# A change to a kernel

A Trainium2 kernel in Tile. Each change is traced through the code before it is run; then its result is given, and at the end why.

## The inputs

From the reference program:

~~~python
kernel_name = 'mk_conv_preact_d4_conv_nchw1024_54e504'
~~~

The reference program's inputs, by name, type and shape:

~~~text
x: float32 [1, 1024, 64, 64]
L0_conv_log_A: float32 [64]
L0_conv_dt_w: float32 [1, 64]
L0_conv_dt_b: float32 [1]
L0_conv_ln_w: float32 [64, 64]
L0_conv_ln_b: float32 [64, 64]
L1_conv_weight: float32 [1024, 1024]
L1_conv_bias: float32 [1024, 1]
L2_conv_in_proj_w: float32 [3072, 1024]
L2_conv_in_proj_b: float32 [3072]
L2_conv_dw_w: float32 [1024, 1, 3]
L2_conv_dw_b: float32 [1024]
L2_conv_dbc_w: float32 [34, 1024]
L2_conv_dbc_b: float32 [34]
L2_conv_A_log: float32 [2, 8]
L2_conv_Dparam: float32 [2]
L2_conv_mobius: float32 [2, 4]
L2_conv_out_proj_w: float32 [1024, 1024]
L2_conv_out_proj_b: float32 [1024]
L3_conv_weight: float32 [1024, 1024]
L3_conv_bias: float32 [1024, 1]
~~~

## The kernel

This version passes the check below. Parts that the changes do not touch are left out, as marked.

~~~python
from contextlib import ExitStack
import numpy as np
import concourse.bass as bass
import concourse.tile as tile
from concourse import mybir
from concourse._compat import with_exitstack
F32 = mybir.dt.float32
BF16 = mybir.dt.bfloat16
I32 = mybir.dt.int32
AF = mybir.ActivationFunctionType
ALU = mybir.AluOpType
AX = mybir.AxisListType
PSUM = bass.MemoryType.PSUM
DRAM = bass.MemoryType.DRAM
P = 128
C = 1024
HW = 64
N = HW * HW
CT = C // P
NB = 8
FB = N // NB
TPB = FB // P
NT = N // P
R = FB // HW
# ... lines 25 to 29 left out
LT = LC - S
NK = -(-N // LT)
# ... lines 32 to 36 left out
W1, WX, WR, WG, WO, W3 = range(6)
NW = 3
KH = CT // 2
OG = 2
NG = KH // OG
NP = NB // 2
QB = FB // 2
# ... lines 44 to 48 left out
HN = N // 2
T0 = HN // P
TR = HW // 2
TW = HW // T0
CH = 2
NPIECE = T0 // 4
_PAR = [("b1", CT), ("bin", OI), ("dww", 3 * CT), ("dwb", CT), ("bout", CT), ("b3", CT),
        ("logA", 2), ("lnw", NT), ("lnb", NT), ("dtw", T0), ("dtb", 1),
        ("Alog", S), ("D", 1), ("mob", 4 * HEADS), ("dbcb", HEADS * NF)]
_CST = [("ident", P), ("fold", LC), ("same", P), ("upto", LC), ("far", LC), ("eye", LC), ("eye8", S),
        ("spec", NF2), ("from", 1), ("to", NK), ("group", P), ("row", P),
        ("gx", NT), ("gy", NT), ("flip", 7)]
def _columns(spec):
    at, out = 0, {}
# ... lines 63 to 69 left out
def tile_net(ctx: ExitStack, tc: tile.TileContext, x, par_d, cst_d, w_d, w2_d, dbcw_d, out):
    nc = tc.nc
    const = ctx.enter_context(tc.tile_pool(name="const", bufs=1))
    psum = ctx.enter_context(tc.tile_pool(name="psum", bufs=2, space=PSUM))
    gemm = [None]
    def ps_tp(name):
        return psum.tile([P, FB], F32, tag="tp", name=name)
    dram = ctx.enter_context(tc.tile_pool(name="dram", bufs=1, space=DRAM))
    def ps_tile(tag, bufs, name):
        pool = psum if tag == "tp" else phase[0]
        return pool.tile([P, FB], F32, tag=tag, bufs=bufs, name=name)
    x0_d, x1_d, x2_d = (dram.tile([C, N], F32, name=f"x{i}_d") for i in range(3))
    s_d = [[[dram.tile([P, KH * OG * P], F32, name=f"s{m}_{g}_{i}_d") for i in range(4)]
            for g in range(NG)] for m in range(NW)]
    s2_d = {m: dram.tile([7, 7, P, 2 * QO], F32, name=f"s2_{m}_d") for m in (WG, WO, W3)}
    res_d = dram.tile([C, N], F32, name="res_d")
    tok_d = dram.tile([HEADS * N + NSPEC, DH + NF2], F32, name="tok_d")
    y_d = dram.tile([HEADS * N + P * NK, DH], F32, name="y_d")
# ... lines 88 to 93 left out
    def pcol(name, i, rows=P):
        at = PAR[name].start + i
        return par[:rows, at : at + 1]
    X = [None] * NB
    places = [2, 3, 0, 1]
    def load(nb, d):
        at = places.pop(0)
        places.append(at)
        X[nb] = image[:, :, at * FB : (at + 1) * FB]
        nc.sync.dma_start(X[nb], d[:, nb * FB : (nb + 1) * FB].rearrange("(ct p) n -> p ct n", p=P))
    def save(nb, d):
        nc.scalar.dma_start(d[:, nb * FB : (nb + 1) * FB].rearrange("(ct p) n -> p ct n", p=P), X[nb])
    small = ctx.enter_context(tc.tile_pool(name="small", bufs=2))
    images = ExitStack()
    xpool = images.enter_context(tc.tile_pool(name="xres", bufs=1))
    image = xpool.tile([P, CT, HN], F32, name="image")
    E_ = mybir.EngineType
    stats = const.tile([P, CT, NB, 6], F32, name="stats")
# ... lines 112 to 116 left out
    def finish_of(steps):
        while True:
            try:
                next(steps)
            except StopIteration as stop:
                return stop.value
    def rsqrt(v, n, name, rows=P):
        r = small.tile([P, CT], F32, tag="rs_r", name=f"{name}_r")[:rows, :n]
        t = small.tile([P, CT], F32, tag="rs_t", name=f"{name}_t")[:rows, :n]
# ... lines 126 to 132 left out
    def moments(name, ct0=0, n=CT):
        mv = small.tile([P, 2, CT], F32, tag="gn_mv", name=f"{name}_mv")
# ... lines 135 to 139 left out
    def norm_steps(name, mean, var, n=CT, layernorm=False):
        def tile_(what):
            return small.tile([P, CT], F32, tag=f"gn_{what}", name=f"{name}_{what}")[:, :n]
# ... lines 143 to 152 left out
        v, bias = tile_("v"), tile_("bias")
# ... lines 154 to 161 left out
        nc.vector.scalar_tensor_tensor(bias, centre, -1.0, scale, ALU.mult, ALU.mult)
        return scale, bias
    src = const.tile([P, NK], I32, name="src")
    dst_ = const.tile([P, NK], I32, name="dst")
    nc.vector.tensor_copy(src, cst[:, CST["from"]].to_broadcast([P, NK]))
    nc.vector.tensor_copy(dst_, cst[:, CST["to"]])
    diag = const.tile([P, LC], F32, name="diag")
    nc.vector.tensor_scalar(diag, cst[:, CST["eye"]], pcol("D", 0), None, ALU.mult)
    with tc.tile_pool(name="spec", bufs=1) as sp:
# ... lines 171 to 227 left out
    def sort_work():
        eng, bits = nc.vector, 7
        flip = cst[: HEADS * NT, CST["flip"]]
        def compare(t, new, bit):
# ... lines 232 to 234 left out
            rows, _, w = t.shape
# ... lines 236 to 256 left out
        def turn_over(t, new):
            rows, _, w = t.shape
# ... lines 259 to 263 left out
            nc.scalar.copy(new.rearrange("p c w -> p (c w)"), pt[:w, : 2 * rows])
# ... lines 265 to 294 left out
        for h in range(HEADS):
            r0, full = h * LC + S, (NK - 1) * LT
            perm = perm_d[h * N : (h + 1) * N]
            for idx in (src, dst_):
                nc.gpsimd.dma_start(idx[r0 : r0 + LT, : NK - 1],
                                  perm[:full].rearrange("(k r) o -> r (k o)", r=LT))
                nc.gpsimd.dma_start(idx[r0 : r0 + N - full, NK - 1 :], perm[full:])
    coming = [None]
    def sort_on(quiet, n=2):
        for _ in range(n):
            was = coming[0]
            if was is None or (was == "compare" and not quiet):
                return
            coming[0] = next(order, None)
            if "turn" in (was, coming[0]):
                return
    def pause(n, first=None):
        yield first
        for _ in range(n - 1):
            yield
    def sum_weights(m, pool, dma, parts=2, lag=(0, 0)):
        half = KH * OG * P // parts
        for g, at in ((g, slice(i * half, (i + 1) * half)) for g in range(NG) for i in range(parts)):
            def t(name, src=None):
                w = pool.tile([P, half], F32, tag=f"s_{name}", name=f"s{m}_{g}_{name}_{at.start}", bufs=1)
                if src is not None:
# ... lines 321 to 333 left out
    def sum_weights2(m, pool, dma, width=P, lag=(0, 0)):
# ... lines 335 to 337 left out
        for c in range(2 * QO // width):
            at = slice(c * width, (c + 1) * width)
            w = pool.tile([P, 7, 4, width], F32, tag="s2", name=f"s2_{m}_{c}", bufs=1)
# ... lines 341 to 359 left out
    mean0 = const.tile([P, CT], F32, name="mean0")
    sum0 = const.tile([P, CT, 2 * NPIECE], F32, name="sum0")
    sq0 = const.tile([P, CT, 2 * NPIECE], F32, name="sq0")
    with tc.issue_after(exp_ln.ins), tc.tile_pool(name="l0x", bufs=2) as lx, \
            tc.tile_pool(name="l0x2", bufs=1) as lx2, \
            tc.tile_pool(name="wsum0", bufs=1, side="right") as wsum0, \
            tc.tile_pool(name="l0", bufs=2) as l0, tc.tile_pool(name="ps0", bufs=2, space=PSUM) as ps0, \
            tc.manual_schedule(engines={E_.DVE, E_.Activation, E_.Pool, E_.PE, E_.SP}):
        NU, NI = CT // CH * 2, CT // CH * 2 * NPIECE
# ... lines 369 to 390 left out
        for t in range(T0):
            nc.gpsimd.tensor_scalar(dtm[:, t, :], cst[:, CST["row"]], pcol("dtw", t), None, ALU.mult)
# ... lines 393 to 395 left out
        nmean0 = l0.tile([P, CT], F32, name="nmean0", bufs=1)
        make_scores()
        def unit_stats(u, some):
            c, h = divmod(u, 2)
            for j in some:
                k, i = divmod(j, 4)
                nc.vector.bn_stats(stats[:, c * CH + k, 4 * h + i, :], half(u)[:, k, i * FB : (i + 1) * FB])
# ... lines 403 to 410 left out
        def normalize(n):
            u, j = divmod(n, 4)
            q, k = divmod(j, CH)
            scale, bias = norms[u // 2]
            xn[n] = l0.tile([P, 2, TR, HW // 4], F32, tag=f"xn{k}", name=f"xn{n}")
            part = half(u)[:, k, :].rearrange("p (r a g w) -> p a g r w", r=TR, a=2, g=2)[:, q]
            nc.scalar.activation(xn[n], part, AF.Identity, bias=bias[:, k : k + 1], scale=scale[:, k : k + 1])
# ... lines 418 to 420 left out
        def turn_in(i, share):
            u, g = divmod(i, NPIECE)
            XT[i] = l0.tile([P, 4, CH * P], F32, tag="xt", name=f"xt{i}", bufs=10)
            for b in range(2):
                pt = ps_tp(f"xpt{i}_{b}")
# ... lines 426 to 430 left out
                for j in range(2):
                    at = (u % 2) * T0 + 4 * g + 2 * b + j
                    to, ps = XT[i][:, 2 * b + j, :], pt[:, j * CH * P : (j + 1) * CH * P]
                    if 2 * b + j in share:
                        nc.vector.tensor_scalar(to, ps, pcol("lnw", at), pcol("lnb", at), ALU.mult, ALU.add)
                    else:
                        nc.scalar.activation(to, ps, AF.Identity, bias=pcol("lnb", at), scale=pcol("lnw", at))
        def row_dt(i):
            u, g = divmod(i, NPIECE)
            if g == 0:
                PD[u] = ps0.tile([P, FB], F32, tag="pd", name=f"pd{u}")
# ... lines 442 to 444 left out
        def decay(u, step):
            if step == 0:
# ... lines 447 to 450 left out
                nc.scalar.activation(e, v, AF.Abs, bias=pcol("dtb", 0))
                nc.scalar.activation(e, e, AF.Exp, scale=-1.0)
                nc.scalar.activation(m, v, AF.Relu, bias=pcol("dtb", 0))
                nc.scalar.activation(e, e, AF.Ln, bias=1.0)
# ... lines 455 to 457 left out
            else:
                A[u] = ps0.tile([P, FB], F32, tag="a", name=f"a{u}")
# ... lines 460 to 473 left out
        def turn_back(i):
            PB[i] = []
            for k in range(CH):
                pb = ps0.tile([P, 4, P], F32, tag="pb", name=f"pb{i}_{k}")
                for j in range(4):
                    nc.tensor.transpose(pb[:, j, :], XT[i][:, j, k * P : (k + 1) * P], ident)
                PB[i].append(pb)
        def add_up(i):
            u, g = divmod(i, NPIECE)
            c, h = divmod(u, 2)
            for k in range(CH):
                part = half(u)[:, k, :].rearrange("p (r g q j) -> p g r q j", r=TR, g=4, q=4)[:, g]
                at = h * NPIECE + g
                ps = PB[i][k].rearrange("p j (r q) -> p r q j", r=TR)
                nc.vector.scalar_tensor_tensor(part, ps, 1.0, part, ALU.mult, ALU.add,
                                               accum_out=sum0[:, c * CH + k, at : at + 1])
        def squares(u, j, g=None):
# ... lines 491 to 493 left out
            junk = l0.tile([P, HN // 2], BF16, tag="junk", name=f"junk{u}_{j}_{g}", bufs=1)
            if g is None:
                part, at = half(u)[:, k, q * HN // 2 : (q + 1) * HN // 2], h * NPIECE + q
            else:
                part = half(u)[:, k, :].rearrange("p (r w) -> p r w", r=TR)[:, :, 16 * g : 16 * g + 16]
                at = h * NPIECE + g
                junk = junk[:, :FB].rearrange("p (r w) -> p r w", r=TR)
            nc.scalar.activation(junk, part, AF.Square, bias=nmean0[:, ct : ct + 1], accum_out=sq0[:, ct, at : at + 1])
        sums = (None for m in (W1, WX) for _ in sum_weights(m, wsum0, nc.gpsimd, lag=(1, 0)))
# ... lines 503 to 534 left out
        chain = iter(())
        for i in range(NI):
# ... lines 537 to 566 left out
            next(chain, None)
# ... lines 568 to 576 left out
            next(sums, None)
        for _ in sums:
# ... lines 579 to 582 left out
        mean1 = const.tile([P, CT], F32, name="mean1")
        var1 = const.tile([P, CT], F32, name="var1")
        off = l0.tile([P, CT], F32, name="off", bufs=1)
# ... lines 586 to 591 left out
    for nb in range(NB // 2, NB):
        X[nb] = image[:, :, (nb - NB // 2) * FB : (nb - NB // 2 + 1) * FB]
    one_step = ExitStack()
    wpool = one_step.enter_context(tc.tile_pool(name="wts", bufs=5, reuse_waits="tile"))
    gemm.append(one_step.enter_context(tc.tile_pool(name="gemm", bufs=2, space=PSUM)))
    bpool = one_step.enter_context(tc.tile_pool(name="bsets", bufs=KH, reuse_waits="tile"))
    turn_ = [0]
    def b_tile(name, k, pair):
        return bpool.tile([P, FB], F32, tag=name, name=f"{name}_{pair}_{k}")
    def b_sets(B, make, first=False, eng=None):
        def plain(name, row, col):
            B[name] = []
            for k in range(KH):
                t = b_tile(name, k, B["name"])
                make(t, row * KH + k, col)
                B[name].append(t)
        def comb(name, one, two, ks, eng):
            if name not in B:
                B[name] = [b_tile(name, k, B["name"]) for k in range(KH)]
            for k in ks:
                eng.tensor_tensor(B[name][k], B[one][k], B[two][k], ALU.subtract)
        slow = nc.vector if first else eng or nc.gpsimd
        plain("b21", 1, 0)
        yield
        plain("b11", 0, 0)
        yield
        plain("b22", 1, 1)
        yield
        plain("t1", 0, 1)
        comb("t1", "t1", "b11", range(KH), nc.vector)
        yield
        comb("t2", "b22", "t1", range(KH), slow)
        yield
        for name, one, two in (("t3", "t2", "b11"), ("t4", "b21", "t2")):
            for ks in ((0, 1), (2, 3)):
                comb(name, one, two, ks, eng or nc.gpsimd)
                yield
    def weights(m, g, i):
        w = wpool.tile([P, KH, OG * P], F32, tag="w", name=f"w{m}_{g}_{i}")
        d = w_d[m, g, (0, 1, 3)[i]] if i < 3 else s_d[m][g][i - 3]
        with tc.issue_after(last_keep.ins):
            nc.sync.dma_start(w, d.rearrange("p (k o) -> p k o", k=KH))
        return w
    def multiply(m, B, put, add, fine=False):
        for g in range(NG):
            one, two = ("A", "B") if turn_[0] == 0 else ("B", "A")
            turn_[0] ^= 1
            def banks(tag, what):
                return [gemm[-1].tile([P, FB], F32, tag=tag, name=f"mm{what}_{m}_{B['name']}_{g}_{i}")
                        for i in range(OG)]
            def product(to, i, name, fresh):
                w = weights(m, g, i)
                for o in range(OG):
                    for k in range(KH):
                        nc.tensor.matmul(to[o], w[:, k, o * P : (o + 1) * P], B[name][k],
                                         start=(fresh and k == 0), stop=(k == KH - 1),
                                         skip_group_check=True)
                    if fine and o == 0:
                        yield True
            def out(fn, row, col, ps):
                for o in range(OG):
                    fn(row * KH + g * OG + o, col, ps[o])
            b = banks(two, 2)
            yield from product(b, 1, "b21", True)
            out(put, 0, 0, b)
            yield
            a = banks(one, 1)
            yield from product(a, 0, "b11", True)
            out(add, 0, 0, a)
            yield
            b = banks(two, 3)
            yield from product(b, 6, "b22", True)
            out(put, 0, 1, b)
            yield
            yield from product(a, 4, "t2", False)
            out(put, 1, 0, a)
            yield
            b = banks(two, 7)
            yield from product(b, 5, "t3", True)
            out(put, 1, 1, b)
            yield
            yield from product(a, 3, "t1", False)
            out(add, 0, 1, a)
            out(add, 1, 1, a)
            yield
# ... lines 677 to 683 stand in the diff
                if before is not None:
                    before(pairs[i])
# ... lines 686 to 694 stand in the diff
            left = 7 * NG * len(mats)
            for m in mats:
                for half in multiply(m, B, lambda o, c, ps: put(m, o, 2 * pair + c, ps),
                                     lambda o, c, ps: add(m, o, 2 * pair + c, ps), fine):
                    if half:
                        yield True
                        continue
                    if tell:
                        yield False
                    left -= 1
                    next(steps if left < 5 else late, None)
# ... lines 706 to 712 stand in the diff
            sc, bi = scale[:, ct : ct + 1], bias[:, ct : ct + 1]
            nc.scalar.activation(t, X[nb][:, ct, :], AF.Identity, bias=bi, scale=sc)
        return make
    def pointwise(name, m, bias_name, order, src, dst):
        norm = finish_of(norm_steps(f"gn{name}", mean1, var1))
        def before(pair):
            for nb in (2 * pair, 2 * pair + 1):
                if X[nb] is None:
                    load(nb, src)
        def put(m, o, nb, ps):
            part = X[nb][:, o, :]
            nc.vector.scalar_tensor_tensor(part, ps, pcol(bias_name, o), part, ALU.add, ALU.add)
        def add(m, o, nb, ps):
            part = X[nb][:, o, :]
            nc.vector.tensor_tensor(part, ps, part, ALU.add)
            take_stats(nb, o)
        def after(pair):
            for nb in (2 * pair, 2 * pair + 1):
                save(nb, dst)
        yield from run(order, [m], normed(norm), put, add, before, after)
    sum_pool = tc.tile_pool(name="sums", bufs=1, side="right")
    sum1 = sum_pool.__enter__()
    def forget(pairs):
        for pair in pairs:
            X[2 * pair] = X[2 * pair + 1] = None
    EARLY, LATE = [0, 1], [2, 3]
    forget(EARLY)
    order = sort_work()
    coming[0] = next(order)
    sums = (busy for f in (sum_weights(WR, sum1, nc.scalar, lag=(1, 1)),
                               sum_weights2(WG, sum1, nc.scalar, lag=(1, 1))) for busy in f)
    with tc.manual_schedule(engines={E_.DVE, E_.PE, E_.Pool, E_.Activation}):
        for i, _ in enumerate(pointwise("l1", W1, "b1", [3, 2] + EARLY, x0_d, x1_d)):
            busy = next(sums, None) if i % 14 < 13 else None
            sort_on(not busy and 3 < i % 14 < 13)
        for _ in sums:
            pass
    sum_pool.__exit__(None, None, None)
    norm2 = group_norm("gn2")
    def before2(pair):
# ... lines 753 to 758 stand in the diff
        both = pa.tile([P, CT, NV], F32, name="both", bufs=1)
        row = pa2.tile([P, 2 * TPB + 1, HEADS, NF2], F32, name="row", bufs=1)
        carry = pa.tile([P, CT, 2], F32, name="carry", bufs=1)
        end = pa.tile([P, CT], F32, name="end", bufs=1)
        xs, done, accs = {}, {}, {}
        dbcb = par[:, PAR["dbcb"]]
        def tok_rows(t0, q, n, c0, h):
            return tok_d[h * N + t0 : h * N + t0 + q * P, c0 : c0 + n].rearrange("(q p) c -> p q c", p=P)
        def conv(o, nb):
            side = nb % 2
            xo = xs[o]
            n = f"{o}_{nb}"
            cv = psa.tile([P, FB], F32, tag="cv", name=f"cvp{n}", bufs=2)
            if side == 1:
                nc.vector.tensor_copy(carry[:, o, :], xo[:, 2 * FB :])
            at = side * FB
            nc.scalar.activation(cv, xo[:, at : at + FB], AF.Identity, bias=pcol("dwb", o),
                                 scale=pcol("dww", 3 * o))
            for t in (1, 2):
                nc.vector.scalar_tensor_tensor(cv, xo[:, at + t : at + t + FB], pcol("dww", 3 * o + t), cv,
                                               ALU.mult, ALU.add)
            if nb == NB - 1:
                e = end[:, o : o + 1]
                nc.vector.tensor_scalar(e, xo[:, 2 * FB : 2 * FB + 1], pcol("dww", 3 * o), pcol("dwb", o),
                                        ALU.mult, ALU.add)
                nc.vector.scalar_tensor_tensor(e, xo[:, 2 * FB + 1 :], pcol("dww", 3 * o + 1), e,
                                               ALU.mult, ALU.add)
            return o, nb, cv
        def turn(o, nb, cv):
            pair, side = divmod(nb, 2)
            h, c0 = o // KH, (o % KH) * P
            t0 = nb * FB - 1
            n = f"{o}_{nb}"
            xt = pa.tile([P, TPB, NV], F32, tag="xt", name=f"l2xt{n}", bufs=3)
            for q0 in (0, 2):
                pt = ps_tp(f"l2pt{n}_{q0}")[:, : 2 * NV]
                for q in range(2):
                    nc.tensor.matmul(pt[:, q * NV : (q + 1) * NV], cv[:, (q0 + q) * P : (q0 + q + 1) * P],
                                     both[:, o, :], start=True, stop=True)
                nc.scalar.copy(xt[:, q0 : q0 + 2, :].rearrange("p q c -> p (q c)"), pt)
            if pair not in accs:
                accs[pair] = pa.tile([P, 2 * TPB + 1, HEADS * NF], F32, tag="acc", name=f"acc{pair}", bufs=2)
            acc = accs[pair][:, side * TPB : (side + 1) * TPB, :]
            old = acc if nb in done else dbcb.unsqueeze(1).to_broadcast([P, TPB, HEADS * NF])
            done[nb] = True
            nc.gpsimd.tensor_tensor(acc, xt[:, :, P:], old, ALU.add)
            xt = xt[:, :, :P]
            if nb == 0:
                nc.sync.dma_start(tok_d[h * N : h * N + P - 1, c0 : c0 + P], xt[1:, 0, :])
                nc.sync.dma_start(tok_rows(t0 + P, TPB - 1, P, c0, h), xt[:, 1:, :])
            else:
                nc.sync.dma_start(tok_rows(t0, TPB, P, c0, h), xt)
        def put2a(m, o, nb, ps):
            pair, side = divmod(nb, 2)
            if side == 0:
                xs[o] = pa.tile([P, 2 + 2 * FB], F32, tag="xs", name=f"xs{o}_{pair}", bufs=4)
                if pair == 0:
                    nc.vector.memset(xs[o][:, :2], 0.0)
                else:
                    nc.vector.tensor_copy(xs[o][:, :2], carry[:, o, :])
            nc.scalar.copy(xs[o][:, 2 + side * FB : 2 + (side + 1) * FB], ps)
        CONVS = 2
        have, ready, due, due2, due3 = set(), [], [], [], []
        def add2a(m, o, nb, ps):
            pair, side = divmod(nb, 2)
            part = xs[o][:, 2 + side * FB : 2 + (side + 1) * FB]
            nc.vector.tensor_tensor(part, ps, part, ALU.add)
            nc.scalar.activation(part, part, AF.Silu, bias=pcol("bin", o))
            have.add((o, nb))
            if side == 0:
                ready.append((o, nb))
                if (o, nb + 1) in have:
                    ready.append((o, nb + 1))
            elif (o, nb - 1) in have:
                ready.append((o, nb))
        def follow():
# ... lines 835 to 838 left out
            due2[:] = []
            for o, nb, ps in made:
                cv = pa.tile([P, FB], F32, tag="cv", name=f"cv{o}_{nb}", bufs=4)
                nc.scalar.activation(cv, ps, AF.Silu)
                due2.append((o, nb, cv))
            due[:] = ready[:CONVS]
            del ready[:CONVS]
        def finish(pair):
            n = 2 * TPB
            yield
            acc = accs[pair].rearrange("p b (h f) -> p b h f", h=HEADS)
            if pair == NP - 1:
                nc.vector.memset(acc[:, n], 0.0)
                nc.scalar.activation(end, end, AF.Silu)
                pe = ps_tp("end_pt")
                nc.tensor.transpose(pe[:CT, :P], end, ident)
                et = pa.tile([CT, P], F32, name="end_t", bufs=1)
                nc.scalar.copy(et, pe[:CT, :P])
                for h in range(HEADS):
                    nc.sync.dma_start(tok_d[h * N + N - 1 : h * N + N, :DH].rearrange("a (b c) -> (a b) c", c=P),
                                      et[h * KH : (h + 1) * KH, :])
                pz = ps_tp("end_dbc")
                for o in range(CT):
                    nc.tensor.matmul(pz[:1, : HEADS * NF], end[:, o : o + 1], both[:, o, P:], start=(o == 0), stop=(o == CT - 1))
                nc.vector.tensor_tensor(accs[pair][:1, n], pz[:1, : HEADS * NF], dbcb[:1], ALU.add)
                n += 1
            def t(name):
                w = pa.tile([P, 2 * TPB + 1, HEADS], F32, tag=f"sp_{name}", name=f"sp_{name}{pair}", bufs=1)
                return w[:, :n]
            f = acc[:, :n]
            v, m, e, u, d = t("v"), t("m"), t("e"), t("u"), t("d")
            nc.vector.tensor_copy(v, f[:, :, :, 0])
            nc.vector.tensor_scalar(m, v, 0.0, None, ALU.max)
            nc.scalar.activation(e, v, AF.Abs)
            nc.scalar.activation(e, e, AF.Exp, scale=-1.0)
            nc.vector.tensor_scalar(u, e, 1.0, None, ALU.add)
            nc.vector.tensor_scalar(d, u, -1.0, None, ALU.add)
            nc.vector.tensor_tensor(d, e, d, ALU.subtract)
            nc.vector.reciprocal(v, u)
            nc.vector.tensor_tensor(d, d, v, ALU.mult)
            nc.scalar.activation(u, u, AF.Ln)
            nc.vector.tensor_tensor(u, u, d, ALU.add)
            nc.vector.tensor_tensor(u, u, m, ALU.add)
            nc.vector.tensor_copy(row[:, :n, :, HS], u)
            t0 = pair * 2 * FB - 1
            for h in range(HEADS):
                nc.vector.tensor_tensor(row[:, :n, h, h * S : (h + 1) * S], f[:, :, h, 1 : 1 + S],
                                        u[:, :, h].unsqueeze(2).to_broadcast([P, n, S]), ALU.mult)
                c0 = (2 * HEADS + h) * S
                nc.vector.tensor_copy(row[:, :n, h, c0 : c0 + S], f[:, :, h, 1 + S :])
                if pair == 0:
                    nc.sync.dma_start(tok_d[h * N : h * N + P - 1, DH:], row[1:, 0, h, :])
                    nc.sync.dma_start(tok_rows(t0 + P, 2 * TPB - 1, NF2, DH, h), row[:, 1 : 2 * TPB, h, :])
                else:
                    nc.sync.dma_start(tok_rows(t0, 2 * TPB, NF2, DH, h), row[:, : 2 * TPB, h, :])
                if n > 2 * TPB:
                    nc.sync.dma_start(tok_d[h * N + N - 1 : h * N + N, DH:], row[:1, 2 * TPB, h, :])
        forget(LATE)
        with tc.manual_schedule(engines={E_.DVE, E_.PE, E_.Pool, E_.Activation}):
            nc.sync.dma_start(both[:, :, P:], dbcw_d)
            nc.gpsimd.tensor_copy(both[:, :, :P], ident.unsqueeze(1).to_broadcast([P, CT, P]))
            nc.gpsimd.memset(row, 0.0)
            ends, i = iter(()), -1
            for half in run(EARLY + LATE, [WX], normed(norm2), put2a, add2a, before2,
                            last_eng=nc.vector, fine=True, tell=True):
                if half:
                    if due3:
                        turn(*due3.pop(0))
                elif half is False:
                    follow()
                if half is not None:
                    continue
                i += 1
                if i > 14 and i % 14 == 4:
                    ends = finish(i // 14 - 1)
                next(ends, None)
# ... lines 915 to 926 stand in the diff
        for g in (*G2, *B2[0], *B2[1]):
# ... lines 928 to 947 stand in the diff
            nc.gpsimd.indirect_dma_start(
                out=g[:, :], out_offset=None, in_=tok_d[:, :],
                in_offset=bass.IndirectOffsetOnAxis(ap=src[:, k : k + 1], axis=0),
            )
        def step_sums(k):
            steps_[k] = ds = pb.tile([P, LC], F32, tag="ds", name=f"ds{k}")
            nc.scalar.activation(ds, cst[:, CST["upto"]], AF.Identity, scale=rows[k][:, DH + HS : DH + HS + 1])
        def turn_rows(k):
            pr = ps_tp(f"pr{k}")
            R, BC, D = pr[:, :LC], pr[:BW, LC : LC + P + LC], pr[:, 2 * LC + P : 3 * LC + P]
            nc.tensor.matmul(BC, rows[k][:, DH + NF2 - BW :], turn, start=True, stop=True)
            nc.tensor.matmul(R, cst[:, CST["same"]], steps_.pop(k), start=True, stop=True)
            return R, BC, D
        def spread_decay(k, R, BC, D):
            bts, cd = B2[k % 2]
            cts = pb.tile([HS, LC], F32, tag="cts", name=f"cts{k}")
            nc.vector.tensor_copy(cts, BC[64 + 2 * HS : 64 + 3 * HS, P:])
            nc.vector.tensor_copy(bts[:HS], BC[64 : 64 + HS, :P])
            nc.gpsimd.tensor_tensor(cd[:HS], cts.unsqueeze(1).to_broadcast([HS, S, LC]),
                                    eye8.unsqueeze(2).to_broadcast([HS, S, LC]), ALU.mult)
            cj = pb.tile([P, 1], F32, tag="cj", name=f"cj{k}")
            nc.vector.scalar_tensor_tensor(D, R, 1.0, cst[:, CST["eye"]], ALU.mult, ALU.mult,
                                           accum_out=cj)
            nc.vector.scalar_tensor_tensor(D, R, cj, cst[:, CST["far"]], ALU.subtract, ALU.max)
            E = decay_[k] = pb.tile([P, S, LC], F32, tag="E", name=f"E{k}")
            nc.vector.tensor_tensor(E, D.unsqueeze(1).to_broadcast([P, S, LC]),
                                    negA.unsqueeze(2).to_broadcast([P, S, LC]), ALU.mult)
        def cross(k):
            bts, cd = B2[k % 2]
            pg = psb.tile([P, FB], F32, tag="g", name=f"pg{k}")
            nc.tensor.matmul(pg, bts, cd.rearrange("p s t -> p (s t)"), start=True, stop=True)
            return pg
        def weigh(k, pg):
            E = decay_.pop(k)
            Ef = E.rearrange("p s t -> p (s t)")
            nc.vector.tensor_tensor(Ef, Ef, pg, ALU.mult)
            K = pg[:, :LC]
            nc.vector.tensor_reduce(K, E.rearrange("p s t -> p t s"), AX.X, ALU.add)
            for h in range(HEADS):
                at = slice(h * LC, (h + 1) * LC)
                nc.vector.tensor_tensor(G2[k % 2][at, at], K[at], diag[at], ALU.add)
        def apply(k):
            py = psb.tile([P, FB], F32, tag="y", name=f"py{k}")
            nc.tensor.matmul(py, G2[k % 2], rows.pop(k)[:, :DH], start=True, stop=True)
            if k + 1 < NK:
                for h in range(HEADS):
                    nc.scalar.copy(rows[k + 1][h * LC : h * LC + S, :DH], py[h * LC : h * LC + S])
            y = pb.tile([P, DH], F32, tag="y", name=f"y{k}")
            nc.scalar.copy(y, py)
            return y
        def scatter(k, y):
            nc.gpsimd.indirect_dma_start(
# ... lines 1000 to 1018 stand in the diff
            for k in range(-1, NK + 1):
                upto = first + (k + 2) * (total - first) // (NK + 2)
                turned = turn_rows(k + 1) if k + 1 < NK else None
                if k > 0:
                    weigh(k - 1, pgs.pop(k - 1))
                if turned is not None:
                    spread_decay(k + 1, *turned)
                if k + 2 < NK:
                    step_sums(k + 2)
                next_units(upto)
                y = apply(k - 1) if k > 0 else None
                if 0 <= k < NK:
                    pgs[k] = cross(k)
                if k + 1 < NK:
                    nc.scalar.activation(decay_[k + 1], decay_[k + 1], AF.Exp)
                if y is not None:
                    scatter(k - 1, y)
                if 3 < k + 4 < NK:
                    gather(k + 4)
                next_units(upto)
                next(sums, None)
                if len(silus) > 4 or k > NK - 4:
                    activate(4)
            while given < total:
                next_units(total)
            next(units, None)
            while silus:
# ... lines 1046 to 1051 stand in the diff
    xq = ctx.enter_context(tc.tile_pool(name="xq", bufs=4, reuse_waits="tile"))
    bq = ctx.enter_context(tc.tile_pool(name="bq", bufs=13, reuse_waits="tile"))
    tq = ctx.enter_context(tc.tile_pool(name="tq", bufs=2, reuse_waits="tile"))
    yq = ctx.enter_context(tc.tile_pool(name="yq", bufs=2, reuse_waits="tile"))
    pq = ctx.enter_context(tc.tile_pool(name="pq", bufs=2, space=PSUM))
    JOB, HALVES = 49, {"C": (0, 0), "Q": (1, 1), "V": (1, 0)}
    def two_steps(jobs, norm, src_d):
        at = {}
        held = {}
        inner = {}
        bank = {}
        def then(slot, f):
            at.setdefault(slot, []).append(f)
        def tile_of(j, name):
            if (j, name) not in held:
                held[j, name] = bq.tile([P, KH, FB], F32, tag="b", name=f"q{name}_{jobs[j][1]}_{jobs[j][2]}")
            return held[j, name]
        def piece(t, row, col):
            return t[:, 2 * row : 2 * row + 2, col * QB : (col + 1) * QB]
        def rows_of(d, row, nb, k0=0, n=KH):
            r0 = (row * KH + k0) * P
            return d[r0 : r0 + n * P, nb * FB : (nb + 1) * FB].rearrange("(k p) n -> p k n", p=P)
        def fetch(d, pair, row, col, key):
            held[key] = t = xq.tile([P, KH, FB], F32, tag="x", name="x" + "_".join(map(str, key)))
            nc.scalar.dma_start(t, rows_of(d, row, 2 * pair + col))
        def less(eng, to, a, b):
            eng.tensor_tensor(to, a, b, ALU.subtract)
        def fill(j, name, row, col, k):
            ct = row * KH + k
            nc.scalar.activation(tile_of(j, name)[:, k], held[j, "x", name][:, k], AF.Identity,
                                 bias=norm[1][:, ct : ct + 1], scale=norm[0][:, ct : ct + 1])
        def comb(j, to, a, b, k):
            less(nc.vector, tile_of(j, to)[:, k], tile_of(j, a)[:, k], tile_of(j, b)[:, k])
        def inner_sum(j, name, i):
            if i == 0:
                for r in range(2):
                    for c in range(2):
                        inner[j, name, f"b{r + 1}{c + 1}"] = piece(tile_of(j, name), r, c)
            t = f"t{i + 1}"
            inner[j, name, t] = tq.tile([P, 2, QB], F32, tag=t, name=f"{t}_{name}_{jobs[j][1]}_{jobs[j][2]}")
            a, b = (("b12", "b11"), ("b22", "t1"), ("t2", "b11"), ("b21", "t2"))[i]
            less(nc.gpsimd, inner[j, name, t], inner[j, name, a], inner[j, name, b])
        def gate(j, name, row, col, k, step):
            m, pair = jobs[j][1:]
            c = tile_of(j, name)
            if step == 0:
                nc.scalar.activation(c[:, k], c[:, k], AF.Silu, bias=pcol("bin", (m - WX) * CT + row * KH + k))
                nc.scalar.activation(c[:, k], c[:, k], AF.Silu)
            elif step == 1:
                pt = ps_tp(f"ypt{pair}_{name}{k}")
                for q in range(TPB):
                    nc.tensor.transpose(pt[:, q * P : (q + 1) * P],
                                        held[j, "y", name][:, q, k * P : (k + 1) * P], ident)
                nc.vector.tensor_tensor(c[:, k], c[:, k], pt, ALU.mult)
            else:
                nc.gpsimd.dma_start(c[:, k : k + 2], rows_of(res_d, row, 2 * pair + col, k, 2), accum_op=ALU.add)
        def load_y(j, name, row, col):
            held[j, "y", name] = t = yq.tile([P, TPB, DH], F32, tag="y", name=f"yq{jobs[j][2]}_{name}")
            nb = 2 * jobs[j][2] + col
            nc.scalar.dma_start(t, y_d[row * N + nb * FB : row * N + (nb + 1) * FB, :].rearrange(
                "(q p) c -> p q c", p=P))
        def quarter_stats(t, row, nb, k):
            nc.vector.bn_stats(stats[:, row * KH + k, nb, :], t[:, k])
        def plan(j):
            kind, m, pair = jobs[j]
            s0 = j * JOB
            final = j == len(jobs) - 1
            order = ORDER_B if kind == "out" else ORDER_A
            def on(slot, f, *a):
                then(s0 + slot, lambda: f(*a))
            if kind != "out":
                for name, row, col, slot, when in (("b11", 0, 0, -25, -14), ("b12", 0, 1, -14, -3),
                                                   ("b21", 1, 0, -10, -1), ("b22", 1, 1, 1, 8)):
                    on(slot, fetch, src_d, pair, row, col, (j, "x", name))
                    for k in range(KH):
                        on(when + k, fill, j, name, row, col, k)
                late = [(1, "t1", "b12", "b11"), (9, "t2", "b22", "t1"), (13, "t3", "t2", "b11"), (27, "t4", "b21", "t2")]
# ... lines 1129 to 1180 left out
            for name, row, col, when in done:
                nb = 2 * pair + col
                if quick:
                    first = {"C": 8, "Q": 30, "V": 37, "Z": 48}[name] if kind == "last" else min(when.values()) - 12
                    on(first, fetch, src_d, pair, row, col, (j, "x", name))
                for k, slot in when.items():
                    o = row * KH + k
                    def one(name=name, nb=nb, row=row, k=k, o=o):
                        c = tile_of(j, name)[:, k]
                        if kind == "last":
                            x = held[j, "x", name][:, k]
                            nc.vector.scalar_tensor_tensor(c, c, pcol("b3", o), x, ALU.add, ALU.add)
                            return
                        nc.scalar.activation(c, c, AF.Silu, bias=pcol("bout", o))
# ... lines 1195 to 1198 left out
                    if kind == "last":
                        on(slot + (0 if final else 2), lambda name=name, nb=nb, k=k, o=o: (
                            nc.sync if final else nc.scalar).dma_start(
                                out[o * P : (o + 1) * P, nb * FB : (nb + 1) * FB], tile_of(j, name)[:, k]))
# ... lines 1203 to 1217 left out
        def emit(j, outer, kind, row, col, ps):
# ... lines 1219 to 1221 left out
            if outer in fresh:
                to = piece(tile_of(j, fresh[outer]), row, col)
                if kind == "put":
                    nc.scalar.copy(to, ps)
                else:
                    nc.vector.tensor_tensor(to, ps, to, ALU.add)
            elif kind == "put" and outer in ("P2", "P7"):
                to = piece(tile_of(j, "C" if outer == "P2" else "V"), row, col)
                nc.vector.tensor_tensor(to, ps, piece(tile_of(j, "Z"), row, col), ALU.add)
            else:
                to = piece(tile_of(j, {"P2": "C", "P6": "Z", "P7": "V", "P4": "V", "P3": "Z"}[outer]), row, col)
                nc.vector.tensor_tensor(to, ps, to, ALU.add)
        def product(j, outer, name):
            _, m, pair = jobs[j]
            (a, block), (b, operand) = SIDES[outer], SIDES[name]
            w = wq.tile([P, 2, QO], F32, tag="w", name=f"wq{m}_{pair}_{outer}{name}")
# ... lines 1238 to 1245 left out
            if new:
                bank[j, outer, tag] = pq.tile([P, OG, QB], F32, tag=tag, name=f"q{m}_{pair}_{outer}{name}")
            ps = bank[j, outer, tag]
            for o in range(OG):
                for k in range(2):
                    nc.tensor.matmul(ps[:, o, :], w[:, k, o * P : (o + 1) * P], rhs[:, k, :],
                                     start=(new and o == 0 and k == 0), stop=(k == 1), skip_group_check=True)
            for kind, row, col in {"P1": [("put", 0, 0)], "P2": [("add", 0, 0)], "P6": [("put", 1, 0)],
                                   "P7": [("put", 1, 1)], "P5": [("put", 0, 1), ("add", 1, 1)],
                                   "P4": [("add", 1, 0)], "P3": [("add", 0, 1)]}[name]:
                emit(j, outer, kind, row, col, ps)
# ... lines 1257 to 1259 left out
        for slot in range(min(at), max(max(at), end + 6) + 1):
# ... lines 1261 to 1269 left out
    with tc.manual_schedule(engines={E_.DVE, E_.PE, E_.Pool, E_.Activation}):
        two_steps([job for pair in range(NP) for job in (("gate", WG, pair), ("out", WO, pair))], norm2, x1_d)
    norm3 = group_norm("gn3")
    with tc.manual_schedule(engines={E_.DVE, E_.PE, E_.Pool, E_.Activation}):
        two_steps([("last", W3, pair) for pair in range(NP)], norm3, x2_d)
# ... lines 1275 to 1282 left out
def _constants():
# ... lines 1284 to 1290 left out
    c[:, CST["upto"]] = (t < S) | (r <= t)
# ... lines 1292 to 1298 left out
    c[:, CST["to"]] = HEADS * N + np.arange(NK)[None, :] * P + p
# ... lines 1300 to 1309 left out
def kernel(**inputs):
# ... lines 1311 to 1319 left out
    par[:, PAR["bin"]] = cols(g["L2_conv_in_proj_b"])
    par[:, PAR["dww"]] = g["L2_conv_dw_w"].reshape(CT, P, 3).transpose(1, 0, 2).reshape(P, 3 * CT)
# ... lines 1322 to 1335 left out
    def halves(w):
        v = w.reshape(2, NG, OG * P, 2, KH, P)
        return v.transpose(1, 0, 3, 5, 4, 2).reshape(NG, 4, P, KH * OG * P)
# ... lines 1339 to 1341 left out
    arrays = {
# ... lines 1343 to 1348 left out
        "dbcw": g["L2_conv_dbc_w"].T.reshape(CT, P, HEADS * NF).transpose(1, 0, 2),
# ... lines 1350 to 1358 left out
~~~

## The check

Each version is built for the chip and then run in the instruction-level simulator with its race detector on. The run must end, and the outputs must be finite and agree with the reference within bounds. A version can fail by a data race, a semaphore race, a deadlock, NaN or inf, wrong values, a read of memory that it has not written, or a refusal by the build. The simulator fills memory that was never written with NaN and refuses most reads of bytes that still belong to an earlier tile. Tile gives a tile its slot at its first write; tiles of one tag take their slots in the order in which the code first writes them, while other ready work may be reordered; a deadlock over slots is found when the kernel is built.

## Change 1, to the kernel above

~~~diff
--- before.py
+++ after.py
@@ -677,7 +677,8 @@
             yield from product(b, 2, "t4", False)
             out(add, 1, 0, b)
             yield
-    def run(pairs, mats, make, put, add, before=None, after=None, last_eng=None, fine=False, tell=False):
+    last_B = [None]
+    def run(pairs, mats, make, put, add, before=None, after=None, last_eng=None, fine=False, tell=False, B=None):
         def sets(i):
             B = {"name": f"{mats[0]}_{pairs[i]}"}
             def steps():
@@ -686,9 +687,12 @@
                 yield from b_sets(B, lambda t, ct, col: make(t, ct, 2 * pairs[i] + col), first=(i == 0),
                                   eng=last_eng if i == len(pairs) - 1 else None)
             return B, steps()
-        B, steps = sets(0)
-        for _ in range(5):
-            next(steps)
+        if B is None:
+            B, steps = sets(0)
+            for _ in range(5):
+                next(steps)
+        else:
+            steps = iter(())
         for i, pair in enumerate(pairs):
             late = steps
             nxt, steps = sets(i + 1) if i + 1 < len(pairs) else (None, iter(()))
@@ -706,7 +710,7 @@
                     yield
             if after is not None:
                 after(pair)
-            B = nxt
+            last_B[0], B = B, nxt
     def normed(norm):
         scale, bias = norm
         def make(t, ct, nb, eng=[0]):
@@ -753,6 +757,23 @@
         for nb in (2 * pair, 2 * pair + 1):
             if X[nb] is None:
                 load(nb, x1_d)
+    rg_pool = tc.tile_pool(name="l2r", bufs=4)
+    rg_pools = [rg_pool.__enter__()]
+    part, silus = {}, []
+    def put2b(m, o, nb, ps):
+        rg_pools.append(rg_pools.pop(0))
+        part[o, nb] = rg_pools[-1].tile([P, FB], F32, tag="rg", name=f"rg{o}_{nb}")
+        nc.scalar.copy(part[o, nb], ps)
+    def add2b(m, o, nb, ps):
+        r = part.pop((o, nb))
+        nc.vector.tensor_tensor(r, ps, r, ALU.add)
+        silus.append((o, nb, r))
+    def activate(n):
+        for o, nb, r in silus[:n]:
+            nc.scalar.activation(r, r, AF.Silu, bias=pcol("bin", CT + o))
+        for o, nb, r in silus[:n]:
+            nc.sync.dma_start(res_d[o * P : (o + 1) * P, nb * FB : (nb + 1) * FB], r)
+        del silus[:n]
     with tc.tile_pool(name="l2a", bufs=2) as pa, tc.tile_pool(name="l2a2", bufs=1) as pa2, \
             tc.tile_pool(name="ps2a", bufs=1, space=PSUM) as psa:
         NV = P + HEADS * NF
@@ -915,12 +936,24 @@
                 sort_on(3 < i % 14 < 13 or i > 44)
             while coming[0] is not None:
                 sort_on(True)
+            forget(EARLY)
+            units = run([3, 2] + EARLY, [WR], normed(norm2), put2b, add2b, before2, fine=True, B=last_B[0])
+            total, first, given = NP * 2 * NG * 7, 13, 0
+            def next_units(upto):
+                nonlocal given
+                if given < upto:
+                    given += 1
+                    next(units, None)
             while ready or due or due2 or due3:
                 follow()
+                for _ in range(2):
+                    next_units(total)
+                activate(len(silus))
             for _ in finish(NP - 1):
                 pass
-    with tc.tile_pool(name="l2r", bufs=9) as prg, tc.tile_pool(name="l2g", bufs=5) as pgat, tc.tile_pool(name="l2b", bufs=2) as pb, tc.tile_pool(name="l2h", bufs=1) as ph, \
+    with tc.tile_pool(name="l2r2", bufs=5) as prg, tc.tile_pool(name="l2g", bufs=5) as pgat, tc.tile_pool(name="l2b", bufs=2) as pb, tc.tile_pool(name="l2h", bufs=1) as ph, \
             tc.tile_pool(name="ps2b", bufs=1, space=PSUM) as psb:
+        rg_pools.append(prg)
         G2 = [ph.tile([P, P], F32, name=f"G{i}") for i in range(2)]
         B2 = [(ph.tile([MW, P], F32, name=f"bts{i}"), ph.tile([MW, S, LC], F32, name=f"cd{i}"))
               for i in range(2)]
@@ -928,20 +961,6 @@
             nc.gpsimd.memset(g, 0.0)
         eye8 = cst[: HEADS * S, CST["eye8"]]
         turn = cst[:, CST["ident"].start : CST["fold"].stop]
-        part, silus = {}, []
-        def put2b(m, o, nb, ps):
-            part[o, nb] = prg.tile([P, FB], F32, tag="rg", name=f"rg{o}_{nb}")
-            nc.scalar.copy(part[o, nb], ps)
-        def add2b(m, o, nb, ps):
-            r = part.pop((o, nb))
-            nc.vector.tensor_tensor(r, ps, r, ALU.add)
-            silus.append((o, nb, r))
-        def activate(n):
-            for o, nb, r in silus[:n]:
-                nc.scalar.activation(r, r, AF.Silu, bias=pcol("bin", CT + o))
-            for o, nb, r in silus[:n]:
-                nc.sync.dma_start(res_d[o * P : (o + 1) * P, nb * FB : (nb + 1) * FB], r)
-            del silus[:n]
         rows, decay_, steps_ = {}, {}, {}
         def gather(k):
             rows[k] = g = pgat.tile([P, DH + NF2], F32, tag="g", name=f"g{k}")
@@ -1000,19 +1019,11 @@
                 out=y_d[:, :], out_offset=bass.IndirectOffsetOnAxis(ap=dst_[:, k : k + 1], axis=0),
                 in_=y[:, :], in_offset=None,
             )
-        forget(EARLY)
-        units = run(LATE + EARLY, [WR], normed(norm2), put2b, add2b, before2, fine=True)
-        total, first, given = NP * 2 * NG * 7, 11, 0
         sums = (None for m in (WO, W3) for _ in sum_weights2(m, ph, nc.sync, 64))
-        def next_units(upto):
-            nonlocal given
-            if given < upto:
-                given += 1
-                next(units, None)
         pgs = {}
         with tc.manual_schedule(engines={E_.DVE, E_.PE, E_.Pool, E_.Activation}):
             while given < first:
-                next_units(first)
+                next_units(total)
             for k in range(4):
                 gather(k)
             step_sums(0)
@@ -1046,6 +1057,7 @@
                 activate(4)
             for _ in sums:
                 pass
+    rg_pool.__exit__(None, None, None)
     one_step.close()
     images.close()
     wq = ctx.enter_context(tc.tile_pool(name="wq", bufs=10, reuse_waits="tile"))
~~~

### Trace

1. Hunks, in order.
- `run` gains `B=None`; `last_B = [None]` is added.
- With `B` given, no `sets(0)` is made and `steps = iter(())`.
- Each pair's end does `last_B[0], B = B, nxt`.
- Pool `l2r` (tag `rg`, bufs=4) opens before `l2a`; `put2b`, `add2b`, `activate` move up. `put2b` rotates `rg_pools`.
- After the WX run, `units` is created with order `[3, 2] + EARLY`; the drain loop issues two units per `follow()` and then `activate(len(silus))`.
- The old `l2r` (bufs=9) becomes `l2r2` (bufs=5), appended to `rg_pools`. The old definitions go; `first` goes from 11 to 13.
- `rg_pool.__exit__` comes before `one_step.close()`.

2. Reused B. Does `last_B[0]` hold pair 3 in full? The WX order is `EARLY + LATE` = 0,1,2,3 and the `for half in run(...)` loop exhausts the generator, so the last assignment stores pair 3's dict. `b_sets` yields nine times: b21, b11, b22, t1, t2, then four for t3 and t4. The first five are taken while the previous pair has `left < 5` (left 4..0, five calls). The other four come from `late` during left 13..5, nine calls. All seven operand sets are therefore written. `norm2` is the same in both runs, so the values are right for WR. Closed.

3. `bpool` has bufs=KH=4 per tag, so one pair fills a tag. Does pair 2's b21 overwrite a set still to be read? Its first write comes when `left` falls to 4, after ten products, which is g=1's b22. The last product on b21 is g=1's first. The next calls make b11 (after t2), b22, t1 and t2 (after t4). Each tag's last read precedes in program order. Closed.

4. Image places. `places` starts at [2,3,0,1]. The l1 run loads pair 0 in 2,3 and pair 1 in 0,1. The WX run loads pair 2 in 2,3 and pair 3 in 0,1. In WR, X of pair 2 is still present, and `forget(EARLY)` makes pair 0 load into 2,3. That happens in `sets(2)` while pair 2 multiplies, after pair 2's plain sets and t1 have read X. Pair 1 then takes 0,1, holding pair 3, whose B is already built. The loads address the one tile `image`, so Tile orders them behind those reads. Closed.

5. Units. With `fine=True` a product yields `True` after o=0 and then a plain yield at its end, so two units make one product: 4 × 14 × 2 = 112 = `NP * 2 * NG * 7`. Per g the products and rg effects are: P1 b21 puts (0,0), two tiles; P2 b11 adds (0,0); P3 b22 puts (0,1); P4 t2 puts (1,0); P5 t3 puts (1,1); P6 t1 adds (0,1) and (1,1); P7 t4 adds (1,0).

6. How many drain trips? In WX's last g, P6 puts two entries in `ready`: (0,1), whose side 0 is in `have`. P7 puts four: side 0 and side 1 for two values of o. The `follow()` at P6 moves two to `due` (A). The one at P7 makes A into `due2`, takes B (two) into `due` and leaves C (two) in `ready`. Lines 835 to 838 of `follow` are left out; the visible rest fills `due2` from `made` and `due` from `ready`. The condition `while ready or due or due2 or due3` requires C to pass ready, due, due2, due3. If a `follow()` turns what `due3` held on entry and then refills it, the trips are: C to due, C to due2, C to due3, C turned. That is four trips. Were only one entry turned per trip, there would be more. Independently of that, moving C to due and then due2 takes two trips, and a third must carry it out of due2.

7. Drain with four trips, eight units, `rg_pools == [rg_pool]`, so rotation changes nothing.
- Trip 1: P1, rg tiles 1,2 in slots 0,1.
- Trip 2: P2 adds; `activate(2)` issues Silu and the stores, so tiles 1,2 can be released.
- Trip 3: P3, tiles 3,4 in slots 2,3.
- Trip 4: P4, tiles 5,6 in slots 0,1 after the stores.
At the end `given` is 8 and all four slots of `l2r` hold unadded partial sums: (0,1) and (1,0).

8. Next scope. `rg_pools.append(prg)` gives [rg_pool, prg]. `while given < first: next_units(total)` runs units 9 to 13. Unit 10 ends P5 and calls `put` twice. On the first, `rg_pools.append(rg_pools.pop(0))` gives [prg, rg_pool], and `rg_pools[-1]` is `rg_pool`. Tile 7 thus asks for a fifth slot of a four-slot tag. The second call goes to `prg`. Starting the rotation on the other pool would still send one of the two to `rg_pool`.

9. Can a slot of `l2r` come free before tile 7's first write? That write is `nc.scalar.copy(part[o, nb], ps)`. Tiles 3,4 are added only in P6 (unit 12), and tiles 5,6 in P7. Their last accesses are the Silu and the store in `activate`, which is not called until the end of a `k` trip with `len(silus) > 4`. E_.Activation is under `manual_schedule`, so ACT keeps the written order: copy of tile 7, then later the Silu of tile 3. The copy waits for the store of an earlier tile, the store waits for its Silu, and the Silu stands behind the copy on ACT. The Trainium skill states that the ScalarE queue is strict FIFO. The cycle closes.

10. Does another trip count escape? With five or more trips P5 falls inside the drain, where `rg_pool` is the only pool, and tile 7 meets the same full tag before P6. With three trips `given` would be 6: live tiles 3,4, then P4 and P5 each put one tile in `rg_pool`, four in all, and it would fit. Three trips need the hidden lines to turn entries in the same `follow()` that moves them from due2. That sits poorly with the main loop's `if due3: turn(*due3.pop(0))` at the half product, which expects entries left over in `due3`.

11. Steady state, had it got there: at most eight tiles live (two silus and six partials), four per pool since OG=2 alternates them. That would fit 4 and 5, so the fault lies only in the handover, where all live tiles sit in one pool.

12. Remaining places. `r`, `ps` and `part` operands are unchanged and legal: ACT and DVE read PSUM, one PSUM input per add. `l2r` adds 4 × 2 KiB = 8 KiB beside `l2a`; the total there cannot be formed from the printed lines. `rg_pool` exits after the pools opened above it and before `one_step`. No fault is visible there.

13. Weighing. The slot cycle of steps 7 to 9 holds on every schedule once the drain makes four or more trips, as the visible queue stages indicate, and the build finds it. A space refusal is possible but unsupported. The forecast is a deadlock over tag `rg` of `l2r`, at P5's copy.

Verdict before the run: it deadlocks (chance of passing: 14 in 100).

### Result

The version deadlocked.

~~~text
DeadlockException: Deadlock detected!
Tile rg4_7_6647 (needed by I-6648, InstTensorCopy from kernel.py::766) is waiting for a slot of tag 'rg' of pool 'l2r' (bufs=4); all of that tag's slots are held by rg0_7_6518, rg1_7_6520, rg4_6_6554, rg5_6_6556.
Tile s2_4_1_6899 (needed by I-6900, InstDMACopy from kernel.py::342) is waiting for a slot of tag 's2' of pool 'l2h' (bufs=1); all of that tag's slots are held by s2_4_0_6710.
Tile w2_1_5_7041 (needed by I-7042, InstDMACopy from kernel.py::633) is waiting for a slot of tag 'w' of pool 'wts' (bufs=5); all of that tag's slots are held by w2_0_2_6665, w2_1_0_6825, w2_1_1_6739, w2_1_4_6976, w2_1_6_6877.
If the tiles on a line above must be live at the same time, raise bufs= for their tag or give some of them another tag.
  line 1367, in kernel: with tile.TileContext(nc) as tc:
~~~

## Trying a fix

Steps 7 to 9 hold: rg4_7 is P5's first put; rg0_7, rg1_7, rg4_6 and rg5_6 fill `l2r`'s four slots. P5 must take both tiles from `prg`. Step 11 miscounts: with `> 4`, four finished tiles stay unstored, and with six partials need ten slots, against nine.

~~~diff
--- before.py
+++ after.py
@@ -954,5 +954,5 @@
     with tc.tile_pool(name="l2r2", bufs=5) as prg, tc.tile_pool(name="l2g", bufs=5) as pgat, tc.tile_pool(name="l2b", bufs=2) as pb, tc.tile_pool(name="l2h", bufs=1) as ph, \
             tc.tile_pool(name="ps2b", bufs=1, space=PSUM) as psb:
-        rg_pools.append(prg)
+        rg_pools[:] = [prg, prg] + rg_pools * 2
         G2 = [ph.tile([P, P], F32, name=f"G{i}") for i in range(2)]
         B2 = [(ph.tile([MW, P], F32, name=f"bts{i}"), ph.tile([MW, S, LC], F32, name=f"cd{i}"))
@@ -1049,5 +1049,5 @@
                 next_units(upto)
                 next(sums, None)
-                if len(silus) > 4 or k > NK - 4:
+                if len(silus) > 3 or k > NK - 4:
                     activate(4)
             while given < total:
~~~

P5 and P3 now use `prg`, P4 and P1 `l2r`. With `> 3`, P7's trip stores P3's and P5's tiles, and P2's trip stores P4's and P1's. Each pool then peaks at four live tiles, within 4 and 5 slots, without added space. The remaining risk is a fault in the reused operands or left-out lines that the deadlock hid; none shows in printed code. Chance of passing: 80 in 100.

The patched version passed the check.

The pass shows that the two edits together suffice; the peak of four live `rg` tiles per pool is a count from the code. Neither edit ran alone, so the need for `> 3` rests on the count, and the patched version was not run on a chip. It cures the fault, giving up strict alternation per tile. With `> 3` each firing of `activate(4)` still finds at least four tiles until the last trips. "must take both tiles from `prg`" is too strong: more slots in `l2r` would also serve. "P7's trip stores P3's and P5's tiles" fits the handover; in later groups P6's trip stores them.

## Why change 1 failed

A slot that a write on ACT needs must not depend on work written later on ACT, here a Silu. `manual_schedule` lists that engine, so the written order stands. Before the change all WR tiles shared one pool of nine, and the drain ran none of them.

The second rule is that a threshold must be counted from the phase in which the work enters. Before the change, `len(silus) > 4` fired after P2 and after P6 and left two each time, so P5 brought the peak to eight. The drain's `activate(len(silus))` empties the list after P2. P6 then leaves four, P7 makes six and fires, two remain, and the next P2 makes four again without firing. This second shortage follows from the code; no run showed it alone.

On a chip. The build stops while the instructions are being ordered, so no program exists and nothing reaches a chip.

The trace in hindsight. Steps 7 to 9 decided it and hold.

Step 11 is false: "at most eight tiles live (two silus and six partials)" and "the fault lies only in the handover". The drain has already activated the first two tiles, so four silus can wait under `len(silus) > 4` beside six partials: ten, against 4 + 5 = 9 slots. For the same reason the "it would fit" of step 10 holds only for the first P5: with three trips the P5 of the next group would still meet this shortage.

Step 6 rested on left-out lines of `follow`. The runs settle its doubt. Both tiles of `t2` sit in `l2r`, and rotation over two pools would have split them, so `t2` ran in the drain. The patched version leaves the drain as it was and passes; had `t3` also put its tiles there, `l2r` would still have been full. The drain therefore makes four trips.

To carry over. When a tag is split over two pools and some work starts before the second pool opens, count the live tiles in each pool at the handover, and recount the later peak if early activations shift which tiles remain unreleased under a threshold.
